# A change to a kernel

A Trainium2 kernel in Tile for eight cores. Each change is traced through the code before it is run; then its result is given, and at the end why.

## The reference

~~~python
import numpy as np
import jax
import jax.numpy as jnp
def _softmax(x, axis=-1):
    return jax.nn.softmax(x, axis=axis)
def _gelu(x):
    return jax.nn.gelu(x, approximate=True)
def _silu(x):
    return jax.nn.silu(x)
def _sigmoid(x):
    return jax.nn.sigmoid(x)
def _layernorm(x, axis=-1, eps=1e-05):
    m = jnp.mean(x, axis=axis, keepdims=True)
    v = jnp.var(x, axis=axis, keepdims=True)
    return (x - m) / jnp.sqrt(v + eps)
def _scatter_add(tgt, idx, src, axis=0):
    return tgt.at[idx].add(src)
def _segment_sum(src, seg, n):
    return jax.ops.segment_sum(src, seg, n)
kernel_name = 'mk_seq_postln_d1_jaxref_r8_8682ca'
def setup_float32(seed: int=0):
    np.random.seed(seed)
    _w = jnp.asarray
    def _L0_attn_setup():
        import jax, jax.numpy as jnp
        import numpy as np
        import math
        B, T, E = (1, 256, 128)
        H = 16
        D = E // H
        L = 64
        key = jax.random.key(0)
        ks = jax.random.split(key, 7)
        s = lambda fan: 1.0 / math.sqrt(fan)
        return {'hidden_states': jax.random.normal(ks[0], (B, T, E), dtype=jnp.float32), 'Wq': jax.random.normal(ks[1], (E, E), dtype=jnp.float32) * s(E), 'Wk_down': jax.random.normal(ks[2], (L, E), dtype=jnp.float32) * s(E), 'Wv_down': jax.random.normal(ks[3], (L, E), dtype=jnp.float32) * s(E), 'q_to_latent': jax.random.normal(ks[4], (H, D, L), dtype=jnp.float32) * s(D), 'v_up': jax.random.normal(ks[5], (H, L, D), dtype=jnp.float32) * s(L), 'Wout': jax.random.normal(ks[6], (E, E), dtype=jnp.float32) * s(E)}
    _L0_attn_in = _L0_attn_setup()
    def _L0_ffn_setup():
        import jax, jax.numpy as jnp
        import numpy as np
        B, S, D = (4, 256, 128)
        E, H, TOP_K = (8, 256, 2)
        key = jax.random.key(0)
        k_x, k_g, k_w1, k_w2, k_w3 = jax.random.split(key, 5)
        s_d = 1.0 / np.sqrt(D)
        s_h = 1.0 / np.sqrt(H)
        return {'x': jax.random.normal(k_x, (B, S, D), dtype=jnp.float32), 'w_gate': jax.random.normal(k_g, (D, E), dtype=jnp.float32) * s_d, 'w1': jax.random.normal(k_w1, (E, D, H), dtype=jnp.float32) * s_d, 'w3': jax.random.normal(k_w3, (E, D, H), dtype=jnp.float32) * s_d, 'w2': jax.random.normal(k_w2, (E, H, D), dtype=jnp.float32) * s_h}
    _L0_ffn_in = _L0_ffn_setup()
    _d = {'L0_attn_hidden_states': _L0_attn_in['hidden_states'], 'L0_attn_Wq': _L0_attn_in['Wq'], 'L0_attn_Wk_down': _L0_attn_in['Wk_down'], 'L0_attn_Wv_down': _L0_attn_in['Wv_down'], 'L0_attn_q_to_latent': _L0_attn_in['q_to_latent'], 'L0_attn_v_up': _L0_attn_in['v_up'], 'L0_attn_Wout': _L0_attn_in['Wout'], 'L0_ffn_w_gate': _L0_ffn_in['w_gate'], 'L0_ffn_w1': _L0_ffn_in['w1'], 'L0_ffn_w3': _L0_ffn_in['w3'], 'L0_ffn_w2': _L0_ffn_in['w2']}
    _x0 = _d['L0_attn_hidden_states']
    _d['L0_attn_hidden_states'] = jax.random.normal(jax.random.fold_in(jax.random.key(0), 1), (16, 512, 128), dtype=_x0.dtype)
    del _x0
    return _d
def reference_float32(L0_attn_hidden_states, L0_attn_Wq, L0_attn_Wk_down, L0_attn_Wv_down, L0_attn_q_to_latent, L0_attn_v_up, L0_attn_Wout, L0_ffn_w_gate, L0_ffn_w1, L0_ffn_w3, L0_ffn_w2):
    def _L0_attn_ref(hidden_states, Wq, Wk_down, Wv_down, q_to_latent, v_up, Wout):
        import jax, jax.numpy as jnp
        import numpy as np
        import math
        B, T, E = (1, 256, 128)
        H = 16
        D = E // H
        L = 64
        b, t, e = hidden_states.shape
        h, d, l = q_to_latent.shape
        Q = (hidden_states @ Wq.T).reshape(b, t, h, d)
        latent_k = hidden_states @ Wk_down.T
        latent_v = hidden_states @ Wv_down.T
        q_lat = jnp.einsum('bthd,hdl->bthl', Q, q_to_latent)
        logits = jnp.einsum('bthl,bsl->bhts', q_lat, latent_k) / math.sqrt(l)
        causal = jnp.tril(jnp.ones((t, t), dtype=bool))
        logits = jnp.where(causal[None, None], logits, jnp.float32(-1e+30))
        attn = jax.nn.softmax(logits, axis=-1)
        ctx_lat = jnp.einsum('bhts,bsl->bhtl', attn, latent_v)
        heads = jnp.einsum('bhtl,hld->bthd', ctx_lat, v_up)
        out = heads.reshape(b, t, h * d) @ Wout.T
        return out
    def _L0_ffn_ref(x, w_gate, w1, w3, w2):
        import jax, jax.numpy as jnp
        import numpy as np
        B, S, D = (4, 256, 128)
        E, H, TOP_K = (8, 256, 2)
        bsz, seq_len, embed_dim = x.shape
        xt = x.reshape(-1, embed_dim)
        T = xt.shape[0]
        logits = xt @ w_gate
        top_logits, sel = jax.lax.top_k(logits, TOP_K)
        probs = jax.nn.softmax(top_logits, axis=-1).astype(x.dtype)
        h = jax.nn.silu(jnp.einsum('td,edh->eth', xt, w1)) * jnp.einsum('td,edh->eth', xt, w3)
        y = jnp.einsum('eth,ehd->etd', h, w2)
        t_idx = jnp.arange(T)
        yk = y[sel.T, t_idx[None, :], :]
        out = jnp.einsum('ktd,tk->td', yk, probs)
        return out.reshape(bsz, seq_len, embed_dim)
    x = L0_attn_hidden_states
    x = _layernorm(x + _L0_attn_ref(x, L0_attn_Wq, L0_attn_Wk_down, L0_attn_Wv_down, L0_attn_q_to_latent, L0_attn_v_up, L0_attn_Wout), axis=-1)
    x = _layernorm(x + _L0_ffn_ref(x, L0_ffn_w_gate, L0_ffn_w1, L0_ffn_w3, L0_ffn_w2), axis=-1)
    return x
_drawn_inputs = setup_float32
def setup_float32(seed=0):
    import zlib
    import numpy as np
    out = dict(_drawn_inputs(seed))
    spreads = {}
    factors = {}
    for name, (base, spread) in spreads.items():
        noise = np.random.default_rng([zlib.crc32(name.encode()), seed]).standard_normal(out[name].shape)
        drawn = base * np.exp(spread * noise) if base else spread * noise
        out[name] = jnp.asarray(drawn.astype(out[name].dtype))
    for name, factor in factors.items():
        out[name] = (out[name] * factor).astype(out[name].dtype)
    return out
def setup_inputs():
    return {k: jnp.asarray(v).astype(jnp.bfloat16) for k, v in setup_float32(0).items()}
def reference(**inputs):
    out = reference_float32(**{k: v.astype(jnp.float32) for k, v in inputs.items()})
    return jax.tree.map(lambda v: v.astype(jnp.bfloat16), out)
~~~

## The kernel

This version passes the check below.

~~~python
import concourse.bass as bass
import concourse.tile as tile
from concourse import mybir
BF = mybir.dt.bfloat16
F32 = mybir.dt.float32
ACT = mybir.ActivationFunctionType
ALU = mybir.AluOpType
GROUPS = [list(range(8))]
NB = 2
T = 512
H = 16
NE = 8
def input_shard_spec():
    return {"L0_attn_hidden_states": (("core_a", "core_b", "hbm"), None, None)}
def kernel(tc, ins, outs):
    nc = tc.nc
    hs = ins["L0_attn_hidden_states"]
    out = outs[0]
    with (
        tc.sbuf_pool(name="const", bufs=1) as cp,
        tc.sbuf_pool(name="work", bufs=3) as wp,
        tc.psum_pool(name="acc", bufs=1) as ap,
    ):
        warm = cp.tile([128, 512], BF, name="warm")
        nc.vector.memset(warm[:], 0.0)
        wact = cp.tile([128, 1], F32, name="wact")
        nc.scalar.activation(wact[:], warm[:, 0:1], ACT.Exp)
        identb = cp.tile([128, 128], BF, name="identb")
        nc.gpsimd.memset(identb[:], 1.0)
        nc.gpsimd.affine_select(identb[:], identb[:], pattern=[[-1, 128]], compare_op=ALU.is_equal, fill=0.0, base=0, channel_multiplier=1)
        q2l = cp.tile([128, 64], BF, name="q2l")
        nc.sync.dma_start(out=q2l[:], in_=ins["L0_attn_q_to_latent"].rearrange("h d l -> (h d) l"))
        x = [cp.tile([128, 4, 128], BF, name=f"x{b}") for b in range(NB)]
        nc.sync.dma_start(out=x[0][:].rearrange("p (f j) e -> p f j e", f=2), in_=hs[0].rearrange("(f p j) e -> p f j e", f=2, j=2))
        wkd = cp.tile([64, 128], BF, name="wkd")
        nc.sync.dma_start(out=wkd[:], in_=ins["L0_attn_Wk_down"][:, :])
        wq = cp.tile([128, 128], BF, name="wq")
        nc.sync.dma_start(out=wq[:], in_=ins["L0_attn_Wq"][:, :])
        wvd = cp.tile([64, 128], BF, name="wvd")
        nc.sync.dma_start(out=wvd[:], in_=ins["L0_attn_Wv_down"][:, :])
        vup = cp.tile([64, 16, 8], BF, name="vup")
        nc.sync.dma_start(out=vup[:], in_=ins["L0_attn_v_up"].rearrange("h l d -> l h d"))
        nc.sync.dma_start(out=x[1][:].rearrange("p (f j) e -> p f j e", f=2), in_=hs[1].rearrange("(f p j) e -> p f j e", f=2, j=2))
        wout = cp.tile([128, 128], BF, name="wout")
        nc.sync.dma_start(out=wout[:], in_=ins["L0_attn_Wout"][:, :])
        wgb = cp.tile([128, 8], BF, name="wgb")
        nc.sync.dma_start(out=wgb[:], in_=ins["L0_ffn_w_gate"][:, :])
        w1 = cp.tile([128, NE, 256], BF, name="w1")
        nc.sync.dma_start(out=w1[:], in_=ins["L0_ffn_w1"].rearrange("e d h -> d e h"))
        w3 = cp.tile([128, NE, 256], BF, name="w3")
        nc.sync.dma_start(out=w3[:], in_=ins["L0_ffn_w3"].rearrange("e d h -> d e h"))
        w2 = cp.tile([128, NE, 2, 128], BF, name="w2")
        nc.sync.dma_start(out=w2[:], in_=ins["L0_ffn_w2"].rearrange("e (c p) d -> p e c d", p=128))
        hm = cp.tile([128, 16], F32, name="hm")
        nc.gpsimd.memset(hm[:], 1.0)
        nc.gpsimd.affine_select(hm[:], hm[:], pattern=[[-8, 16]], compare_op=ALU.is_ge, fill=0.0, base=0, channel_multiplier=1)
        nc.gpsimd.affine_select(hm[:], hm[:], pattern=[[8, 16]], compare_op=ALU.is_ge, fill=0.0, base=7, channel_multiplier=-1)
        tri = cp.tile([128, 64], BF, name="tri")
        nc.gpsimd.memset(tri[:], 1.0)
        for o in (0, 64):
            nc.gpsimd.affine_select(tri[o : o + 64, :], tri[o : o + 64, :], pattern=[[1, 64]], compare_op=ALU.is_ge, fill=0.0, base=0, channel_multiplier=-1)
        vd = [cp.tile([128, 8, 8, 18], BF, name=f"vd{b}") for b in range(NB)]
        pz = [cp.tile([128, 2, 2, 2, 64], BF, name=f"pz{i}") for i in range(6)]
        xd = [cp.tile([128, 8, 2, 64], BF, name=f"xd{b}") for b in range(NB)]
        def fill_v(b):
            nc.gpsimd.memset(vd[b][:], 0.0)
            nc.gpsimd.memset(vd[b][0:64, :, :, 8:9], 1.0)
            nc.gpsimd.memset(vd[b][64:128, :, :, 17:18], 1.0)
        for t in pz:
            nc.gpsimd.memset(t[:, :, :, 0, :], 0.0)
        fill_v(0)
        km = [cp.tile([128, 8, 8, 2, 64], BF, name=f"km{b}") for b in range(NB)]
        wvT = cp.tile([128, 128], BF, name="wvT")
        wkT = cp.tile([128, 128], BF, name="wkT")
        wqT = cp.tile([128, 128], BF, name="wqT")
        woutT = cp.tile([128, 128], BF, name="woutT")
        wg = cp.tile([128, 8], F32, name="wg")
        q2lT = cp.tile([64, 128], BF, name="q2lT")
        xT = [cp.tile([128, T], BF, name=f"xT{b}") for b in range(NB)]
        qT = [cp.tile([128, T], BF, name=f"qT{b}") for b in range(NB)]
        kT = [cp.tile([128, T], BF, name=f"kT{b}") for b in range(NB)]
        pvt = [cp.tile([128, 4, 128], BF, name=f"pvt{b}") for b in range(NB)]
        x1 = [cp.tile([128, 4, 128], F32, name=f"x1{b}") for b in range(NB)]
        x1T = [cp.tile([128, T], BF, name=f"x1T{b}") for b in range(NB)]
        xg = [cp.tile([128, NE, T], BF, name=f"xg{b}") for b in range(NB)]
        gTs = [[cp.tile([128, 256], BF, name=f"gT{b}{f}") for f in range(2)] for b in range(NB)]
        sel = cp.tile([128, 4, 128], BF, name="sel")
        rsall = cp.tile([128, 2, 2, 2, 16], F32, name="rsall")
        okt = cp.tile([128, 128], BF, name="okt")
        okc = cp.tile([128, 1], BF, name="okc")
        oki = cp.tile([1, 1], mybir.dt.int32, name="oki")
        ones = cp.tile([128, 1], BF, name="ones")
        neghalf = cp.tile([128, 2], F32, name="neghalf")
        identf = cp.tile([128, 128], F32, name="identf")
        iota8 = cp.tile([128, 8], F32, name="iota8")
        pools = {}
        def bank(tag="misc"):
            return ap.tile([128, 512], F32, name=tag)
        def big():
            return pools["big"].tile([128, 1024], F32, name="big")
        def tpose(dst, src, copy, ps):
            r, c = src.shape[0], src.shape[1]
            psb = ps[:].bitcast(BF)
            nc.tensor.transpose(psb[0:c, 0:r], src, identb[0:r, 0:r])
            copy(dst, psb[0:c, 0:r])
        def transpose_x(b, ps):
            psb = ps[:].bitcast(BF)
            for n in range(4):
                nc.tensor.transpose(psb[:, n * 128 : (n + 1) * 128], x[b][:, n, :], identb[:])
            return xT[b][:].rearrange("c (f p j) -> c f p j", f=2, j=2), psb[:, 0:512].rearrange("c (f j p) -> c f p j", f=2, j=2)
        def dup_x(b):
            nc.gpsimd.tensor_copy(xd[b][:], xT[b][:].rearrange("p (m s) -> p m s", m=8).unsqueeze(2).to_broadcast([128, 8, 2, 64]))
        def v_mm(b, half, tag):
            ps = bank(tag)
            for m in range(4):
                nc.tensor.matmul(ps[:, m * 128 : (m + 1) * 128], lhsT=xd[b][:, half * 4 + m, :, :].rearrange("p a s -> p (a s)"), rhs=wvT[:], start=True, stop=True)
            return ps[:].rearrange("p (m q a d) -> p m q a d", m=4, q=8, a=2)
        def v_evac(b, half, src):
            m = slice(half * 4, half * 4 + 4)
            nc.vector.tensor_copy(vd[b][0:64, m, :, 0:8], src[0:64, :, :, 0, :])
            nc.vector.tensor_copy(vd[b][64:128, m, :, 9:17], src[64:128, :, :, 1, :])
        def mask_k(b, q):
            for k in range(2):
                nc.vector.tensor_scalar(km[b][:, q, :, k, :], kT[b][:].rearrange("p (m s) -> p m s", m=8), hm[:, 2 * q + k : 2 * q + k + 1], None, op0=ALU.mult)
        def score(dst, b, q, m, t0, t1):
            nc.tensor.matmul(dst, lhsT=km[b][:, q, m, :, :].rearrange("p k s -> p (k s)"), rhs=qT[b][:, t0:t1], start=True, stop=True)
        def mask(dst, src):
            shape = list(src.shape)
            m = tri[:].unsqueeze(1)
            if len(shape) == 4:
                m = m.unsqueeze(1)
            nc.vector.tensor_tensor(dst, src, m.to_broadcast(shape), op=ALU.mult)
        slot = [0]
        normed = set()
        pvq = []
        late = []
        zn = [0]
        class Part:
            def __init__(self, b, f):
                self.b, self.f, self.acc = b, f, None
            def mm(self, n, q, m, l):
                first = self.acc is None
                if first:
                    self.acc = bank("pv")
                o = self.acc[:, n * 144 + q * 18 : n * 144 + q * 18 + 18]
                nc.tensor.matmul(o, lhsT=l, rhs=vd[self.b][:, m, q, :], start=first, stop=True, skip_group_check=True)
            def normalise(self):
                rs = rsall[:, self.b, self.f, :, :]
                a4 = self.acc[:, 0:288].rearrange("p (n h d) -> p n h d", n=2, h=16)
                nc.vector.reciprocal(rs, a4[:, :, :, 8])
                for n in range(2):
                    nc.vector.tensor_tensor(
                        pvt[self.b][:, 2 * self.f + n, :].rearrange("p (h d) -> p h d", h=16),
                        a4[:, n, :, 0:8],
                        rs[:, n, :].unsqueeze(2).to_broadcast([128, 16, 8]),
                        op=ALU.mult,
                    )
                normed.add((self.b, self.f))
            def zz(self):
                zn[0] += 1
                return pz[zn[0] % 6]
            def pairs01(self, q):
                b, t = self.b, big()
                for i in range(2):
                    score(t[:, i * 256 : i * 256 + 256], b, q + i, 0, 0, 256)
                for i in range(2):
                    o = 512 + i * 256
                    score(t[:, o : o + 192], b, q + i, 1, 64, 256)
                    score(t[:, o + 192 : o + 256], b, q + i, 3, 192, 256)
                a, z = self.expo(t), self.zz()
                def masks():
                    d = a[:, 0:512].rearrange("p (i c s) -> p i c s", i=2, s=64)[:, :, 0, :]
                    mask(d, d)
                    mask(z[:, :, :, 1, :], a[:, 512:1024].rearrange("p (i c s) -> p i c s", i=2, s=64)[:, :, 0:4:3, :])
                l = []
                for i in range(2):
                    o = 512 + i * 256
                    l.append((0, q + i, 0, a[:, i * 256 : i * 256 + 128]))
                    l.append((1, q + i, 0, a[:, i * 256 + 128 : i * 256 + 256]))
                    l.append((0, q + i, 1, self.flat(z, i, 0)))
                    l.append((1, q + i, 1, a[:, o + 64 : o + 192]))
                    l.append((1, q + i, 3, self.flat(z, i, 1)))
                self.after(masks, l)
            def rest0(self):
                self.rest(2, 1, 128)
            def rest1(self):
                self.rest(6, 1, 384)
            def rest(self, m, n, t0):
                b, t = self.b, big()
                for q in range(8):
                    score(t[:, q * 128 : q * 128 + 128], b, q, m, t0, t0 + 128)
                a = self.expo(t)
                def masks():
                    d = a[:].rearrange("p (q c s) -> p q c s", q=8, s=64)[:, :, 0, :]
                    mask(d, d)
                self.after(masks, [(n, q, m, a[:, q * 128 : q * 128 + 128]) for q in range(8)])
            def below1(self, q):
                b, t = self.b, big()
                for m in range(4):
                    score(t[:, m * 256 : m * 256 + 256], b, q, m, 256, 512)
                a = self.expo(t)
                self.after(lambda: None, [(n, q, m, a[:, m * 256 + n * 128 : m * 256 + n * 128 + 128]) for n in range(2) for m in range(4)])
            def pairs1(self, q):
                b, t = self.b, big()
                for i in range(2):
                    o = i * 512
                    score(t[:, o : o + 256], b, q + i, 4, 256, 512)
                    score(t[:, o + 256 : o + 448], b, q + i, 5, 320, 512)
                    score(t[:, o + 448 : o + 512], b, q + i, 7, 448, 512)
                a, z = self.expo(t), self.zz()
                def masks():
                    v = a[:].rearrange("p (i c s) -> p i c s", i=2, s=64)
                    mask(v[:, :, 0, :], v[:, :, 0, :])
                    mask(z[:, :, :, 1, :], v[:, :, 4:8:3, :])
                l = []
                for i in range(2):
                    o = i * 512
                    l.append((0, q + i, 4, a[:, o : o + 128]))
                    l.append((1, q + i, 4, a[:, o + 128 : o + 256]))
                    l.append((0, q + i, 5, self.flat(z, i, 0)))
                    l.append((1, q + i, 5, a[:, o + 320 : o + 448]))
                    l.append((1, q + i, 7, self.flat(z, i, 1)))
                self.after(masks, l)
            def flat(self, z, i, k):
                return z[:, i, k, :, :].rearrange("p a s -> p (a s)")
            def expo(self, t):
                a = wp.tile([128, 1024], BF, name="a", bufs=10)
                last_exp[0] = nc.scalar.activation(a[:], t[:], ACT.Exp, scale=0.125)
                return a
            def after(self, masks, l):
                late.append(masks)
                ready = max(slot[0] + 4, 6)
                for x in l:
                    pvq.append((ready, "mm", lambda x=x: self.mm(*x)))
                end_slot()
            def last(self):
                ready = pvq[-1][0]
                pvq.append((ready, "norm", self.normalise))
                pvq.append((ready, "gap", lambda: None))
        def run_pv(k):
            n = 0
            while pvq and n < k and pvq[0][0] <= slot[0]:
                _, kind, f = pvq[0]
                if kind != "mm" and n:
                    return
                pvq.pop(0)
                f()
                n = n + 1 if kind == "mm" else k
        def run_late(keep):
            while len(late) > keep:
                late.pop(0)()
        free = []
        last_exp = [None]
        order = mybir.DependencyInfo(mybir.DependencyClass.NoSync, mybir.DependencyReason.DATA)
        active = []
        waiting = []
        finished = set()
        def step():
            if waiting and waiting[0][0] in normed and all(free or (slot[0] - f) % 2 == 1 or slot[0] - f >= 13 for f, _, _ in active):
                key, g = waiting.pop(0)
                active.append((slot[0], key, g))
            for t in list(active):
                if next(t[2], "end") == "end":
                    active.remove(t)
                    finished.add(t[1])
        def end_slot():
            step()
            run_pv(12)
            f = todo.pop(slot[0], None)
            if f is not None:
                f()
            run_late(3)
            slot[0] += 1
        todo = {}
        def layernorm(src):
            st = wp.tile([128, 2, 6], F32, name="st")
            mv = wp.tile([128, 2, 2], F32, name="mv")
            rstd = wp.tile([128, 2], F32, name="rstd")
            for i in range(2):
                nc.vector.bn_stats(st[:, i, :], src[:, i, :])
            for i in range(2):
                nc.vector.bn_aggr(mv[:, i, :], st[:, i, :])
            nc.gpsimd.tensor_scalar(rstd[:], mv[:, :, 1], 1e-5, None, op0=ALU.add)
            nc.gpsimd.tensor_tensor(rstd[:], rstd[:], neghalf[:], op=ALU.pow)
            def scale(dst, eng):
                for i in range(2):
                    eng.tensor_scalar(dst[:, i, :], src[:, i, :], mv[:, i, 0:1], rstd[:, i : i + 1], op0=ALU.subtract, op1=ALU.mult)
            return scale
        def check_sums(dst):
            r = rsall[:].rearrange("p b f n h -> p (b f n h)")
            nc.vector.tensor_scalar(okt[:], r, 1e-20, None, op0=ALU.is_ge)
            nc.vector.scalar_tensor_tensor(okt[:], r, 1e20, okt[:], op0=ALU.is_le, op1=ALU.mult)
            nc.vector.tensor_reduce(dst, okt[:], axis=mybir.AxisListType.X, op=ALU.min)
        def post(b, f):
            s2 = slice(2 * f, 2 * f + 2)
            s256 = slice(256 * f, 256 * f + 256)
            psb = bank()[:].bitcast(BF)
            hT = wp.tile([128, 256], BF, name="hT")
            for n in range(2):
                nc.tensor.transpose(psb[:, n * 128 : (n + 1) * 128], pvt[b][:, 2 * f + n, :], identb[:])
            yield
            (nc.scalar.copy if free else nc.vector.tensor_copy)(hT[:], psb[:, 0:256])
            if not free:
                yield
            ps = bank()
            hTj = hT[:].rearrange("c (p j) -> c j p", j=2)
            for j in range(2):
                nc.tensor.matmul(ps[:, j * 128 : (j + 1) * 128], lhsT=hTj[:, j, :], rhs=woutT[:], start=True, stop=True)
            yield
            r = wp.tile([128, 2, 128], F32, name="r")
            nc.vector.tensor_tensor(r[:].rearrange("p n d -> p (n d)"), x[b][:, s2, :].rearrange("p n d -> p (n d)"), ps[:, 0:256], op=ALU.add)
            scale = layernorm(r)
            yield
            yield
            scale(x1[b][:, s2, :], nc.vector)
            yield
            ps = bank()
            for n in range(2):
                nc.tensor.transpose(ps[:, n * 128 : (n + 1) * 128], x1[b][:, 2 * f + n, :], identf[:])
            yield
            x1Tf = wp.tile([128, 256], F32, name="x1Tf")
            nc.vector.tensor_copy(x1Tf[:], ps[:, 0:256])
            (nc.scalar.copy if free else nc.vector.tensor_copy)(x1T[b][:, s256], ps[:, 0:256])
            if not free:
                yield
            ps = bank()
            for n in range(2):
                nc.tensor.matmul(ps[:, n * 8 : (n + 1) * 8], lhsT=x1Tf[:, n * 128 : (n + 1) * 128], rhs=wg[:], start=True, stop=True)
            yield
            lg = wp.tile([128, 2, 8], F32, name="lg")
            nc.vector.tensor_copy(lg[:].rearrange("p n e -> p (n e)"), ps[:, 0:16])
            top = wp.tile([128, 2, 8], F32, name="top")
            ix = wp.tile([128, 2, 8], mybir.dt.uint16, name="ix")
            th = wp.tile([128, 2, 2], F32, name="th2")
            m1 = wp.tile([128, 2, 8], F32, name="m1")
            m2 = wp.tile([128, 2, 8], F32, name="m2")
            g = wp.tile([128, 2, 8], BF, name="g")
            ixf = wp.tile([128, 2, 2], F32, name="ixf")
            for n in range(2):
                nc.vector.max(top[:, n, :], lg[:, n, :])
            nc.vector.tensor_tensor(th[:, :, 0:1], top[:, :, 0:1], top[:, :, 1:2], op=ALU.subtract)
            nc.scalar.activation(th[:, :, 0:1], th[:, :, 0:1], ACT.Tanh, scale=0.5)
            for n in range(2):
                nc.vector.max_index(ix[:, n, :], top[:, n, :], lg[:, n, :])
            nc.vector.tensor_copy(ixf[:], ix[:, :, 0:2])
            nc.vector.tensor_tensor(m1[:], iota8[:].unsqueeze(1).to_broadcast([128, 2, 8]), ixf[:, :, 0:1].to_broadcast([128, 2, 8]), op=ALU.is_equal)
            nc.vector.tensor_tensor(m2[:], iota8[:].unsqueeze(1).to_broadcast([128, 2, 8]), ixf[:, :, 1:2].to_broadcast([128, 2, 8]), op=ALU.is_equal)
            yield
            yield
            nc.vector.tensor_scalar(th[:, :, 1:2], th[:, :, 0:1], -0.5, 0.5, op0=ALU.mult, op1=ALU.add)
            nc.vector.tensor_scalar(th[:, :, 0:1], th[:, :, 0:1], 0.5, 0.5, op0=ALU.mult, op1=ALU.add)
            nc.vector.tensor_tensor(m2[:], m2[:], th[:, :, 1:2].to_broadcast([128, 2, 8]), op=ALU.mult)
            nc.vector.tensor_tensor(m1[:], m1[:], th[:, :, 0:1].to_broadcast([128, 2, 8]), op=ALU.mult)
            nc.vector.tensor_tensor(g[:], m1[:], m2[:], op=ALU.add)
            if not free:
                yield
            psb = bank()[:].bitcast(BF)
            for n in range(2):
                nc.tensor.transpose(psb[0:8, n * 128 : (n + 1) * 128], g[:, n, :], identb[:])
            yield
            gT = gTs[b][f]
            nc.vector.tensor_copy(gT[0:8, :], psb[0:8, 0:256])
            gd = tc.dram_tile([8, 256], BF, name=f"gd{b}{f}")
            nc.sync.dma_start(out=gd[:], in_=gT[0:8, :])
            gb = cp.tile([128, NE, 256], BF, name=f"gb{b}{f}")
            nc.sync.dma_start(out=gb[:], in_=gd[:].partition_broadcast(128))
            if (b, f) == (1, 1):
                for e in range(0, 4, 2):
                    ps = pools["unit"].tile([128, 512], F32, name="unit")
                    for i in range(2):
                        nc.tensor.matmul(ps[:, i * 256 : i * 256 + 256], lhsT=sel[:, e + i, :], rhs=gT[:], start=True, stop=True)
                    nc.vector.tensor_tensor(xg[b][:, e : e + 2, s256], ps[:].rearrange("p (e t) -> p e t", e=2), x1T[b][:, s256].unsqueeze(1).to_broadcast([128, 2, 256]), op=ALU.mult)
                    yield
            else:
                for _ in range(6):
                    yield
            for e in range(4 if (b, f) == (1, 1) else 0, NE, 4):
                eng = nc.gpsimd if (b, f) == (1, 0) or (b, f, e) == (0, 0, 4) else nc.vector
                eng.tensor_tensor(xg[b][:, e : e + 4, s256], gb[:, e : e + 4, :], x1T[b][:, s256].unsqueeze(1).to_broadcast([128, 4, 256]), op=ALU.mult)
                yield
        def up(w, b, f, e, src):
            t = pools["unit"].tile([128, 512], F32, name="unit")
            s = slice(256 * f, 256 * f + 256)
            rhs = src[b][:, s] if w is w1 else src[b][:, e, s]
            for c in range(2):
                nc.tensor.matmul(t[:, c * 256 : (c + 1) * 256], lhsT=w[:, e, c * 128 : (c + 1) * 128], rhs=rhs, start=True, stop=True)
            return t
        def down(y, e, hx):
            for j in range(2):
                for c in range(2):
                    nc.tensor.matmul(y[:, j * 128 : (j + 1) * 128], lhsT=hx[:, c * 256 + j * 128 : c * 256 + j * 128 + 128], rhs=w2[:, e, c, :], start=(e == 0 and c == 0 and j == 0), stop=(e == NE - 1 and c == 1), skip_group_check=True)
        def finish(b, f, y, eng, flags):
            w = 258 if flags else 256
            mine = cp.tile([128, w], BF, name=f"mine{b}{f}")
            every = cp.tile([128, 8, w], BF, name=f"every{b}{f}")
            r = wp.tile([128, 2, 128], F32, name="r")
            nc.vector.tensor_tensor(r[:].rearrange("p n d -> p (n d)"), x1[b][:, 2 * f : 2 * f + 2, :].rearrange("p n d -> p (n d)"), y[:, 0:256], op=ALU.add)
            if flags:
                nc.gpsimd.memset(mine[:, 257:258], 0.0)
                check_sums(mine[:, 256:257])
            scale = layernorm(r)
            yield
            scale(mine[:, 0:256].rearrange("p (n d) -> p n d", n=2), eng)
            with tc.collective(replica_groups=GROUPS, shared_outs=[every[:]], sems=1) as cc:
                (recv,) = cc.sems
                cc.remote_dma_broadcast_einops(every[:], mine[:], remote_sem=recv, repeat="R p f -> S p R f")
                cc.wait_inc(recv, 16, acquire=[every[:]])
            nc.sync.dma_start(out=out.rearrange("(r b) (f p j) d -> b f p r (j d)", b=2, f=2, j=2)[b, f], in_=every[:, :, 0:256])
            if flags:
                for _ in range(8):
                    yield
                nc.vector.tensor_reduce(okc[:], every[:, :, 256], axis=mybir.AxisListType.X, op=ALU.min)
                yield
                ps = pools["unit"].tile([128, 512], F32, name="unit")
                nc.tensor.matmul(ps[0:1, 0:1], lhsT=okc[:], rhs=ones[:], start=True, stop=True)
                yield
                nc.vector.tensor_copy(oki[:], ps[0:1, 0:1])
        def slow_attention(b):
            sel2 = cp.tile([64, 16, 64], BF, name="sel2")
            neg = cp.tile([128, 128], F32, name="neg")
            mT = cp.tile([64, T], BF, name="mT")
            nc.gpsimd.memset(sel2[:], -1.0)
            for o in (0, 32):
                nc.gpsimd.affine_select(sel2[o : o + 32, :, :], sel2[o : o + 32, :, :], pattern=[[-1, 16], [0, 64]], compare_op=ALU.is_equal, fill=0.0, base=0, channel_multiplier=1)
            nc.gpsimd.memset(neg[:], 0.0)
            nc.gpsimd.affine_select(neg[:], neg[:], pattern=[[-1, 128]], compare_op=ALU.is_ge, fill=-1e30, base=0, channel_multiplier=1)
            for n in range(4):
                mx = wp.tile([128, 16], F32, name="mx")
                hl = wp.tile([128, 64], BF, name="hl")
                nc.vector.memset(hl[:], 0.0)
                for h in range(H):
                    w = 128 * n + 128
                    ps = pools["slow"].tile([128, 512], F32, name="s")
                    nc.tensor.matmul(ps[:, 0:w], lhsT=qT[b][:, 128 * n : w], rhs=km[b][:, h // 2, 0 : 2 * n + 2, h % 2, :], start=True, stop=True)
                    nc.vector.tensor_tensor(ps[:, w - 128 : w], ps[:, w - 128 : w], neg[:], op=ALU.add)
                    nc.vector.tensor_reduce(mx[:, h : h + 1], ps[:, 0:w], axis=mybir.AxisListType.X, op=ALU.max)
                nc.vector.tensor_copy(hl[:, 0:16], mx[:])
                nc.vector.tensor_tensor(hl[:, 32:48], mx[:], hl[:, 0:16], op=ALU.subtract)
                psb = bank()[:].bitcast(BF)
                nc.tensor.transpose(psb[0:64, 0:128], hl[:], identb[:])
                nc.vector.tensor_copy(mT[:, 128 * n : 128 * n + 128], psb[0:64, 0:128])
            for f in range(2):
                p = Part(b, f)
                for q in range(8):
                    for m in range(4 * f + 4):
                        t0, t1 = max(64 * m, 256 * f), 256 * f + 256
                        c0 = t0 - 256 * f
                        ps = pools["slow"].tile([128, 512], F32, name="s")
                        nc.tensor.matmul(ps[:, c0:256], lhsT=km[b][:, q, m, :, :].rearrange("p k s -> p (k s)"), rhs=qT[b][:, t0:t1], start=True, stop=False)
                        nc.tensor.matmul(ps[:, c0:256], lhsT=sel2[:, 2 * q : 2 * q + 2, :].rearrange("p k s -> p (k s)"), rhs=mT[:, t0:t1], start=False, stop=True)
                        a = wp.tile([128, 256], BF, name="as")
                        nc.scalar.activation(a[:, c0:256], ps[:, c0:256], ACT.Exp, scale=0.125)
                        if 64 * m >= 256 * f:
                            for o in (0, 64):
                                d = a[o : o + 64, c0 : c0 + 64]
                                nc.gpsimd.affine_select(d, d, pattern=[[1, 64]], compare_op=ALU.is_ge, fill=0.0, base=0, channel_multiplier=-1)
                            if c0 % 128:
                                nc.vector.memset(a[:, c0 - 64 : c0], 0.0)
                        for n in range(c0 // 128, 2):
                            p.mm(n, q, m, a[:, 128 * n : 128 * n + 128])
                p.normalise()
        def slow():
            for b in range(NB):
                slow_attention(b)
            for b in range(NB):
                for f in range(2):
                    for _ in post(b, f):
                        pass
            for b in range(NB):
                for f in range(2):
                    y = bank("pv")
                    for e in range(NE):
                        t1 = up(w1, b, f, e, x1T)
                        u = wp.tile([128, 512], BF, name="u", bufs=6)
                        nc.scalar.activation(u[:], t1[:], ACT.Silu)
                        t3 = up(w3, b, f, e, xg)
                        hx = wp.tile([128, 512], BF, name="hx", bufs=6)
                        nc.vector.tensor_tensor(hx[:], u[:], t3[:], op=ALU.mult)
                        down(y, e, hx)
                    for _ in finish(b, f, y, nc.vector, False):
                        pass
        def first():
            fill = bank("pv")
            def keep_warm(n):
                for _ in range(n):
                    nc.tensor.matmul(fill[:, 0:256], lhsT=warm[:, 0:128], rhs=warm[:, 0:256], start=True, stop=True)
            keep_warm(8)
            tpose(q2lT[:], q2l[:], nc.vector.tensor_copy, big())
            keep_warm(3)
            ps = big()
            nc.tensor.matmul(ps[:, 0:128], lhsT=wkd[:], rhs=q2lT[:], start=True, stop=True)
            nc.vector.tensor_copy(wkT[:], ps[:, 0:128])
            dst, src = transpose_x(0, big())
            nc.vector.tensor_copy(dst[:, 0, :, :], src[:, 0, :, :])
            nc.scalar.copy(dst[:, 1, :, :], src[:, 1, :, :])
            dup_x(0)
            tpose(wqT[:], wq[:], nc.scalar.copy, big())
            keep_warm(4)
            ps = big()
            nc.tensor.matmul(ps[:, 0:512], lhsT=wkT[:], rhs=xT[0][:], start=True, stop=True)
            nc.scalar.copy(kT[0][:], ps[:, 0:512])
            ps = big()
            nc.tensor.matmul(ps[:, 0:512], lhsT=wqT[:], rhs=xT[0][:], start=True, stop=True)
            nc.vector.tensor_copy(qT[0][:], ps[:, 0:512])
            for q in range(3):
                mask_k(0, q)
            keep_warm(9)
            for q in range(8):
                nc.gpsimd.memset(km[1][:, q, :, :, :], 0.0)
            def side0():
                ps = bank()
                nc.tensor.matmul(ps[:, 0:128], lhsT=wvd[:], rhs=vup[:].rearrange("l h d -> l (h d)"), start=True, stop=True)
                yield
                nc.vector.tensor_copy(wvT[:], ps[:, 0:128])
                yield
                va, vb = v_mm(0, 0, "misc"), v_mm(0, 1, "pv")
                yield
                v_evac(0, 0, va)
                yield
                v_evac(0, 1, vb)
                fill_v(1)
                dst, src = transpose_x(1, bank())
                yield
                for f in range(2):
                    nc.vector.tensor_copy(dst[:, f, :, :], src[:, f, :, :])
                dup_x(1)
                yield
                ps = bank()
                nc.tensor.matmul(ps[:], lhsT=wkT[:], rhs=xT[1][:], start=True, stop=True)
                yield
                nc.vector.tensor_copy(kT[1][:], ps[:])
                for h in range(H):
                    s8 = slice(8 * h, 8 * h + 8)
                    nc.sync.dma_start(out=km[1][s8, h // 2, :, h % 2, :], in_=kT[1][s8, :].rearrange("p (m s) -> p m s", m=8))
                yield
                ps = bank()
                nc.tensor.matmul(ps[:], lhsT=wqT[:], rhs=xT[1][:], start=True, stop=True)
                yield
                nc.vector.tensor_copy(qT[1][:], ps[:])
                yield
                va = v_mm(1, 0, "misc")
                yield
                v_evac(1, 0, va)
                yield
                va = v_mm(1, 1, "misc")
                yield
                v_evac(1, 1, va)
                yield
                tpose(woutT[:], wout[:], nc.vector.tensor_copy, bank())
                nc.vector.tensor_copy(wg[:], wgb[:])
                nc.gpsimd.memset(neghalf[:], -0.5)
                nc.gpsimd.memset(ones[:], 1.0)
                nc.gpsimd.tensor_copy(identf[:], identb[:])
                nc.gpsimd.memset(gTs[1][1][:], 0.0)
                nc.gpsimd.memset(sel[:], 1.0)
                nc.gpsimd.affine_select(sel[:], sel[:], pattern=[[-1, 4], [0, 128]], compare_op=ALU.is_equal, fill=0.0, base=0, channel_multiplier=1)
                nc.gpsimd.iota(iota8[:], pattern=[[1, 8]], base=0, channel_multiplier=0, allow_small_or_imprecise_dtypes=True)
            normed.add("go")
            waiting.append(("go", side0()))
            for b, f in ((0, 1), (0, 0), (1, 0), (1, 1)):
                waiting.append(((b, f), post(b, f)))
            for k, q in ((0, 3), (2, 4), (4, 5), (6, 6), (7, 7)):
                todo[k] = lambda q=q: mask_k(0, q)
        def attention0():
            p = Part(0, 1)
            for q in range(0, 8, 2):
                p.below1(q)
                p.below1(q + 1)
                p.pairs1(q)
            p.rest1()
            p.last()
        def attention1():
            p = Part(0, 0)
            for q in range(0, 8, 2):
                p.pairs01(q)
            p.rest0()
            p.last()
            p = Part(1, 0)
            for q in range(0, 8, 2):
                p.pairs01(q)
            p.rest0()
            p.last()
            p = Part(1, 1)
            p.rest1()
            for q in range(0, 8, 2):
                if q == 6:
                    p.pairs1(q)
                p.below1(q)
                p.below1(q + 1)
                if q != 6:
                    p.pairs1(q)
            p.last()
        def second():
            pend = []
            ys = {}
            def run_down(keep):
                while len(pend) > keep:
                    b, f, e, hx = pend.pop(0)
                    if e == 0:
                        ys[b, f] = bank("pv")
                    down(ys[b, f], e, hx)
                    if e == NE - 1:
                        last = (b, f) == (1, 1)
                        active.append((-100, ("out", b, f), finish(b, f, ys[b, f], nc.vector if last else nc.gpsimd, (b, f) == (0, 1))))
            def half_slot():
                slot[0] += 1
                run_late(0)
                run_pv(100)
                step()
            def multiply(b, f, e, u):
                while (b, f) not in finished:
                    half_slot()
                t3 = up(w3, b, f, e, xg)
                hx = wp.tile([128, 512], BF, name="hx", bufs=6)
                if e % 2 == 1:
                    h3 = wp.tile([128, 512], BF, name="h3", bufs=4)
                    nc.scalar.copy(h3[:], t3[:])
                    nc.vector.tensor_tensor(hx[:], u[:], h3[:], op=ALU.mult)
                else:
                    nc.vector.tensor_tensor(hx[:], u[:], t3[:], op=ALU.mult)
                pend.append((b, f, e, hx))
                run_down(2)
            prev = None
            for b, f in ((0, 1), (0, 0), (1, 0), (1, 1)):
                for e in range(NE):
                    t1 = up(w1, b, f, e, x1T)
                    u = wp.tile([128, 512], BF, name="u", bufs=6)
                    tc.add_manual_dep(nc.scalar.activation(u[:], t1[:], ACT.Silu).ins, last_exp[0].ins.name, order, reason="order")
                    half_slot()
                    if prev is not None:
                        multiply(*prev)
                    prev = (b, f, e, u)
            multiply(*prev)
            run_down(0)
            while active:
                half_slot()
        E = mybir.EngineType
        with tc.psum_pool(name="big", bufs=3) as pools["big"]:
            with tc.manual_schedule(engines={E.PE, E.DVE, E.Activation}):
                first()
                attention0()
            with tc.manual_schedule(engines={E.PE, E.DVE, E.Activation}):
                attention1()
        with tc.psum_pool(name="unit", bufs=6, reuse_waits="tile") as pools["unit"]:
            with tc.manual_schedule(engines={E.Activation, E.Pool}):
                free.append(1)
                second()
        with tc.psum_pool(name="slow", bufs=2) as pools["slow"], tc.psum_pool(name="units", bufs=4) as pools["unit"]:
            ok = nc.values_load(oki[:], min_val=0, max_val=128)
            with tc.If(ok != 128):
                slow()
~~~

## The check

Each version is built for the chip and then run in the instruction-level simulator with its race detector on. The run must end, and the outputs must be finite and agree with the reference within bounds. A version can fail by a data race, a semaphore race, a deadlock, NaN or inf, wrong values, a read of memory that it has not written, or a refusal by the build. The simulator fills memory that was never written with NaN and refuses most reads of bytes that still belong to an earlier tile. Tile gives a tile its slot at its first write; tiles of one tag take their slots in the order in which the code first writes them, while other ready work may be reordered; a deadlock over slots is found when the kernel is built.

## Change 1, to the kernel above

~~~diff
--- before.py
+++ after.py
@@ -225,7 +225,7 @@
                 return z[:, i, k, :, :].rearrange("p a s -> p (a s)")
             def expo(self, t):
                 a = wp.tile([128, 1024], BF, name="a", bufs=10)
-                last_exp[0] = nc.scalar.activation(a[:], t[:], ACT.Exp, scale=0.125)
+                last_exp[0] = nc.scalar.activation(a[:], t[:], ACT.Exp, scale=4.0)
                 return a
             def after(self, masks, l):
                 late.append(masks)
~~~

### Trace

1. The diff has one hunk, in `expo`: the immediate scale of the fast path's `ACT.Exp` goes from 0.125 to 4.0. It touches the values in tag `a` (bufs=10), and from there `pz`, the `pv` bank, `rsall`, `pvt` and all that follows. No shape, tag, slot, bank, semaphore or instruction count changes. `slow_attention` has its own `ACT.Exp, scale=0.125`, which is unaltered.

2. Legality: 4.0 is an immediate like 0.125, and the Trainium skill gives ACTIVATE as func(scale * in + bias). Both manual schedules issue the same instructions in the same order, so no new slot cycle or space demand arises.

3. Size of the values: hidden states are standard normal and each weight is scaled by one over the square root of its fan. A raw q·k over 64 latents therefore has a spread near 8. The reference divides by 8; the fast path now multiplies by 4, so exponents have a spread near 32. fp32 exp overflows past about 88, or 2.75 spreads. There are 16 batches, 16 heads and 512 queries, so many entries become +inf. Others underflow to 0.

4. What follows in the fast path: `mask` multiplies by `tri`, and inf times 0 is NaN. In `mm`, `rhs=vd[self.b][:, m, q, :]` holds zero blocks for the other head, so an inf in one head makes NaN in the pair's other columns. Even without inf, the softmax would be 32 times too sharp. Fast results are therefore certainly wrong. Does anything discard them?

5. The guard: `nc.vector.reciprocal(rs, a4[:, :, :, 8])` writes all of `rsall` over the four parts, the sums coming from the ones columns 8 and 17. `check_sums` tests r >= 1e-20, then (r <= 1e20) times that. An inf sum gives r = 0, failing the first test. A NaN fails both compares, giving 0 * 0. A zero sum gives inf, failing the second. So `okt` stays in {0, 1}, free of NaN, and the min puts 0 in `mine[:, 256:257]` for bad partitions.

6. Do all cores agree? The flag column travels in `every[:, :, 256]` from all eight ranks; `okc` is the min over ranks and the matmul with `ones` counts good partitions. One bad partition anywhere gives `oki` below 128 on every core, inside the bounds `min_val=0, max_val=128`. So `tc.If(ok != 128)` is taken everywhere and the broadcasts in `slow` have all peers. The flag shares its `mine` tile with NaN data, but in separate columns.

7. Inputs of `slow`: it reads `qT`, `km`, `vd`, `x`, `woutT` and `wg`, none derived from the exp. `km[1]` comes from the memsets and the 16 DMAs in `side0`; `vd` is still the finite v with ones.

8. First trip, n=0, h=0: w=128, lhsT `qT[b][:, 0:128]`, rhs blocks m=0..1. `neg` adds -1e30 above the diagonal, then the max is taken. At n=3, w=512 and m runs 0..7, one bank. `hl` splits the max into a bf16 part and a remainder at column 32; `sel2` carries -1 at rows h and 32+h, so the second matmul subtracts the raw max before the exp at 0.125. Exponents are at most about 0 where allowed; future keys are replaced by `affine_select`, a select and not a product.

9. The second score at f=0, m=1: c0=64, and `a[:, c0 - 64 : c0]` is zeroed before `a[:, 0:128]` is read. At m=3, c0=192, columns 128 to 191 are zeroed and only n=1 is used. No unwritten column is read.

10. Can stale NaN survive? `Part.mm` starts with start=True at n=0, q=0, clearing the bank's bits, so each later region overwrites first, as the Trainium skill says for clear bits. `down` does the same. `post` rewrites `x1`, `x1T`, rows 0:8 of `gTs`, `gb` and `xg`; rows 8 and up of `gTs[1][1]` keep the memset zero. `finish(..., False)` writes every slice of `out` again, under Tile's dependencies.

11. Two doubts remain. NaN passes through `max_index`, the router and the first writes to `out`; a simulator that stops at any intermediate non-finite value would fail it as E. No printed line says that it does; the check names the outputs. Also `slow` now executes where the passing run skipped it, with its collectives inside the If, which leaves some room for a race.

12. Forecast: the fast result is ruined, `check_sums` catches it, and the untouched slow path rewrites the output correctly. The riskiest new access is the second write of `out`, closed by `with tc.If(ok != 128): slow()` following `second()`. A pass is likelier than E.

Verdict before the run: it passes the check (chance of passing: 62 in 100).

### Result

The version produced NaN or inf.

~~~text
concourse.bass_interp.WorkerFailure: Worker process crashed during simulation: 1 (exit code 1), 2 (exit code 1), 3 (exit code 1), 4 (exit code 1), 5 (exit code 1), 6 (exit code 1), 7 (exit code 1), 8 (exit code 1)
Worker 1 raised bass_rust.NonfiniteError: dt.float32@big_263_set:[[1024, 128], [1, 1024]]_acted has 1026 nonfinite elements, 0.78277587890625%
(The other workers' errors are in this exception's `raised`, and on stderr.)
~~~

## Trying a fix

Step 3 found the overflow and step 11 the stop: 1026 of the [128, 1024] activation values for `big_263_set` are nonfinite, 0.7828%. Keeping `scale=4.0` needs scores divided by 32; `wkT` feeds both `kT` tiles, so `km[1]`'s DMAs are covered, and `slow_attention` must match.

~~~diff
--- before.py
+++ after.py
@@ -450,5 +450,5 @@
                         nc.tensor.matmul(ps[:, c0:256], lhsT=sel2[:, 2 * q : 2 * q + 2, :].rearrange("p k s -> p (k s)"), rhs=mT[:, t0:t1], start=False, stop=True)
                         a = wp.tile([128, 256], BF, name="as")
-                        nc.scalar.activation(a[:, c0:256], ps[:, c0:256], ACT.Exp, scale=0.125)
+                        nc.scalar.activation(a[:, c0:256], ps[:, c0:256], ACT.Exp, scale=4.0)
                         if 64 * m >= 256 * f:
                             for o in (0, 64):
@@ -490,5 +490,5 @@
             ps = big()
             nc.tensor.matmul(ps[:, 0:128], lhsT=wkd[:], rhs=q2lT[:], start=True, stop=True)
-            nc.vector.tensor_copy(wkT[:], ps[:, 0:128])
+            nc.vector.tensor_scalar(wkT[:], ps[:, 0:128], 0.03125, None, op0=ALU.mult)
             dst, src = transpose_x(0, big())
             nc.vector.tensor_copy(dst[:, 0, :, :], src[:, 0, :, :])
~~~

The factor 0.03125 times 4.0 is exactly 0.125, and a power of two leaves bf16 mantissas alone, so every exponent returns to its value in the passing kernel. The evacuation stays one VectorE instruction from PSUM at the same place in the manual schedule, with no new tile. `slow_attention` subtracts an equally scaled maximum, so its exponents match too. The small risk is the different instruction form. Chance of passing: 96 in 100.

The patched version passed the check.

The run confirms that the fast path passes with `scale=4.0` kept and 0.03125 folded into `wkT`; the patched version was not run on a chip. It cures the overflow and keeps the printed line, but the exponents are back at 0.125 times the unscaled scores, so the larger scale no longer sharpens the softmax. The cause's "step 11 the stop" overstates: that step raised it as a doubt. No run tested the `slow_attention` hunk alone, and a passing run should skip that code. The copy into `wqT` could carry the factor instead.

## Why change 1 failed

The deciding rule is arithmetic from the code: `expo` subtracts no maximum, so scale times raw score must stay below about 88.7, where fp32 exp overflows. With 0.125 the spread near 1 protected that line. The flag and `slow()` come later and could not save the run. The simulator's refusal ended this run, so the run does not show what the inf and NaN would have done further on.

The trace in hindsight. Step 3 holds. Step 11 went wrong in dismissing the stop: "No printed line says that it does; the check names the outputs." The check does ask for finite outputs, but it also lists "NaN or inf" as a failure apart from "wrong values", without limiting it to the outputs. That should have made the first overflowing `expo` weigh more than everything in steps 5 to 10. Step 12 instead ranked a rescue at the end above a near-certain event at the start.

Step 3's 2.75 spreads (88/32) is right for a spread of 32. A normal tail there holds about 0.3%, while the reported tile shows 0.78%, so its tail is heavier or its spread wider; the conclusion stands. Step 2's "Both manual schedules" is a miscount, since the code opens `tc.manual_schedule` three times; nothing turns on it.

Step 5's claim that a NaN fails both compares rests on no printed line. The failing run stopped before the flag, and the pass of the patched version does not test the rescue either: with finite sums `ok` should be 128 and `slow` skipped. The race that step 11 left open there is therefore still untested.

To carry over. When a change enlarges the scale of an Exp that has no maximum subtracted, estimate the largest exponent against fp32's limit near 88.7 first. Under a check that stops at nonfinite values on the way, a later fallback that repairs the output does not save the run.
